# A change to a kernel

A Trainium2 kernel in raw Bass. Each change is traced through the code before it is run; then its result is given, and at the end why.

## The inputs

From the reference program:

~~~python
kernel_name = 'mk_adaln_ffn_d2_seqx_r8_c5d1bc'
~~~

The reference program's inputs, by name, type and shape:

~~~text
x: float32 [64, 32, 512]
cond_128: float32 [64, 128]
fside_S_0: float32 [32]
L0_cond_W0: float32 [128, 128]
L0_cond_b0: float32 [128]
L0_cond_W1: float32 [128, 128]
L0_cond_b1: float32 [128]
L0_cond_W2: float32 [128, 8]
L0_cond_b2: float32 [8]
L0_cond_weight: float32 [8, 32, 32, 1]
L0_cond_bias_k: float32 [8, 32]
L0_ffn_gate_w: float32 [8, 512]
L0_ffn_base_w: float32 [512, 512]
L0_ffn_base_b: float32 [512]
L0_ffn_lora_A: float32 [8, 16, 512]
L0_ffn_lora_B: float32 [8, 512, 16]
L1_cond_weight: float32 [32, 8, 9]
L1_cond_c_weight: float32 [32, 128]
L1_ffn_router_w: float32 [4, 512]
L1_ffn_A: float32 [4, 16, 512]
L1_ffn_B: float32 [4, 512, 16]
~~~

## The kernel

This version passes the check below. Parts that the changes do not touch are left out, as marked.

~~~python
from contextlib import ExitStack
import concourse.bass as bass
from concourse import mybir
F32 = mybir.dt.float32
F32R = mybir.dt.float32r
ALU = mybir.AluOpType
ACT = mybir.ActivationFunctionType
AX_X = mybir.AxisListType.X
def two_layer_mixer(nc: bass.Bass, x, cond, fside, W0, b0, W1, b1, W2, b2, mix_w, mix_b,
                    gate_w, base_w, base_b, lora_A, lora_B, conv_w, ctx_w, router_w, A1, B1, out):
    P = 128
    NB, C, D = x.shape
    TT = NB * C // P
    BT = P // C
    TG = 4
    G = TT // TG
    DC = D // P
    CD = cond.shape[1]
    K0 = W2.shape[1]
    E0, R, _ = lora_A.shape
    ER0 = E0 * R
    LG = ER0 + E0
    E1 = router_w.shape[0]
    ER1 = E1 * R
    PJ = ER1 + E1
    CI, TAPS = conv_w.shape[1:]
    PAD = TAPS // 2
    TA = 5
    TB = TAPS - TA
# ... lines 30 to 34 left out
    with ExitStack() as ctx:
        def sb(name, shape, dt=F32):
            return ctx.enter_context(nc.sbuf_tensor(name, shape, dt))
        def sem(name):
            return ctx.enter_context(nc.semaphore(name))
# ... lines 40 to 55 left out
        mixb_s = sb("mixb_s", [K0, BT, C])
# ... lines 57 to 79 left out
        attT = sb("attT", [K0, NB])
        mixT = sb("mixT", [P, TT, P])
        mixbias = sb("mixbias", [P, TT])
# ... lines 83 to 92 left out
        a1_rows = nc.dram_tensor("a1_rows", [2, PAD + D + PAD, PJ], F32, kind="Internal").ap()
# ... lines 94 to 104 left out
        xr = sb("xr", [P, TG, D])
        xb = sb("xb", [P, TG, D])
        c0f = sb("c0f", [P, TG, D])
        c0h = sb("c0h", [P, TG, D], F32R)
# ... lines 109 to 121 left out
        mwT = sb("mwT", [P, TG * P], F32R)
        def gate_tiles(n, e):
            return dict(top=sb(f"top{n}", [P, TG]), above=sb(f"above{n}", [P, TG, e, 2, e]),
                        eq=sb(f"eq{n}", [P, TG, e, e]), rank=sb(f"rank{n}", [P, TG, e]),
                        dif=sb(f"dif{n}", [P, TG, e]), ex=sb(f"ex{n}", [P, TG, e]),
                        kept=sb(f"kept{n}", [P, TG, e]), tot=sb(f"tot{n}", [P, TG]),
                        inv=sb(f"inv{n}", [P, TG]), w=sb(f"w{n}", [P, TG, e]))
        gate0 = gate_tiles(0, E0)
        gate1 = gate_tiles(1, E1)
        ps = ctx.enter_context(nc.psum_tensor("ps", [P, 8, 512], F32))
        TP0, TP1, ZA, ZB, PR, Y = 0, 1, 2, 3, 4, 5
        MISC = 3
        y_bank = [Y, Y + 1, Y + 2, Y]
        def z_banks(t, l0):
            return (ZA, ZB) if l0 or t % 2 else (Y, Y + 1)
        def d_bank(t, l0):
            return ZA + t % 2 if l0 else ZA + t if t < 2 else Y + t - 2
        consts = sem("consts")
        const_step = sem("const_step")
        in_cond, in_w0, in_b0, in_w1, in_b1, in_w2, in_b2, in_mixw, in_mixb = (
            sem(f"in_{n}") for n in ("cond", "w0", "b0", "w1", "b1", "w2", "b2", "mixw", "mixb"))
        in_base = [sem(f"in_base{c}") for c in range(DC)]
        in_lg, in_baseb, in_lb, in_conv, in_ctx, in_fside, in_a1, in_b1e = (
            sem(f"in_{n}") for n in ("lg", "baseb", "lb", "conv", "ctx", "fside", "a1", "b1e"))
        x_in = [sem(f"x_in{t}") for t in range(TG)]
        out_done = [sem(f"out_done{t}") for t in range(TG)]
        condT_mm, condT_ok, h1_mm, h1_ok, h2_mm, h2_ok, att_mm = (
            sem(n) for n in ("condT_mm", "condT_ok", "h1_mm", "h1_ok", "h2_mm", "h2_ok", "att_mm"))
        att_max, att_exp, att_inv, att_ok, att3_zero, attT_mm, att3_hi, att3_ok, attT_ok = (
            sem(n) for n in ("att_max", "att_exp", "att_inv", "att_ok", "att3_zero", "attT_mm",
                             "att3_hi", "att3_ok", "attT_ok"))
        mixw3_zero, mixw3_hi, mixw3_ok, warm_ok, lgT_mm, lg_ok = (
            sem(n) for n in ("mixw3_zero", "mixw3_hi", "mixw3_ok", "warm_ok", "lgT_mm", "lg_ok"))
        mixb_mm, mixb_ok, ctx_mm, ctx_ok, mixw_mm, mixw_a, mixw_v = (
            sem(n) for n in ("mixb_mm", "mixb_ok", "ctx_mm", "ctx_ok", "mixw_mm", "mixw_a", "mixw_v"))
        sum_mm, sum_ok, mix_zero, tap_ok, pad_ok = (
            sem(n) for n in ("sum_mm", "sum_ok", "mix_zero", "tap_ok", "pad_ok"))
        inner_ok, a1_out, in_pj, lgc_ok, pjc_ok, rows_ok, diag_ok = (
            sem(n) for n in ("inner_ok", "a1_out", "in_pj", "lgc_ok", "pjc_ok", "rows_ok", "diag_ok"))
        prep_mm, prep_hi, prep_ok = sem("prep_mm"), sem("prep_hi"), sem("prep_ok")
        c0_mm, c0_full, c0_hi, c0_lo, lg_mm, lg_out = (
            sem(n) for n in ("c0_mm", "c0_full", "c0_hi", "c0_lo", "lg_mm", "lg_out"))
        gate0_step, dif0_ok, ex0_ok, lw_ok, lwT_mm, lwT_hi, lwT_lo = (
            sem(n) for n in ("gate0_step", "dif0_ok", "ex0_ok", "lw_ok", "lwT_mm", "lwT_hi", "lwT_lo"))
# ... lines 166 to 174 left out
        def lg_unit(c0):
            moves = []
            for n, c in enumerate((c0, c0 + 1)):
                moves.append((n * LG, la_s[:, c * P:(c + 1) * P]))
                moves.append((n * LG + ER0, gw_s[:, c * P:(c + 1) * P]))
            return dict(need=[(in_lg, 32)], moves=moves, n=2 * LG,
                        full=lgT[:, c0:c0 + 2, :].rearrange("p c e -> p (c e)"))
        def base_unit(c):
            return dict(need=[(in_base[c], 16)], n=D, hi=base_h[:, c, :], lo=base_l[:, c, :],
                        moves=[(o * P, base_s[:, o, c * P:(c + 1) * P]) for o in range(DC)])
        def ctxw_unit():
            return dict(need=[(in_ctx, 16)], moves=[(0, ctxw_s[:, :])], full=ctxwT[:, :], n=P)
        def lb_unit():
            return dict(need=[(inner_ok, 1)], n=D, hi=lb_h[:, :], lo=lb_l[:, :], spread=DC,
                        moves=[(o * P, lb_s[:, o, :, :].rearrange("p e r -> p (e r)")) for o in range(DC)])
        def a1_unit():
            return dict(need=[(in_a1, 32)], n=DC * PJ, hi=a1T[:, 0, :, :].rearrange("p c e -> p (c e)"),
                        lo=a1T[:, 1, :, :].rearrange("p c e -> p (c e)"),
                        moves=[(c * PJ, a1_s[:, c * P:(c + 1) * P]) for c in range(DC)])
        def tap_unit(k0, k1):
            return dict(need=[(tap_ok, TAPS)], n=(k1 - k0) * P,
                        hi=tap_h[:, k0:k1, :].rearrange("p k e -> p (k e)"),
                        lo=tap_l[:, k0:k1, :].rearrange("p k e -> p (k e)"),
                        moves=[((k - k0) * P, tapm[:, k, :]) for k in range(k0, k1)])
        def b1e_unit():
            return dict(need=[(inner_ok, 3)], n=D, hi=b1e_h[:, :], lo=b1e_l[:, :], spread=DC,
                        moves=[(o * P, b1e_s[:, o, :, :, :].rearrange("p a e r -> p (a e r)"))
                               for o in range(DC)])
        lg_units = [lg_unit(0), lg_unit(2)]
        for u, bank in zip(lg_units, (TP0, ZA)):
            u["bank"], u["src"] = bank, ps[:, bank, 0:u["n"]]
        units = [a1_unit()] + [base_unit(c) for c in range(DC)] + [ctxw_unit(), lb_unit()]
        N2 = len(units)
        units += [tap_unit(k, k + 3) for k in range(0, TAPS, 3)] + [b1e_unit()]
        N1 = len(units)
        PREP_BANKS = (TP1, ZA, Y, Y + 2, Y + 1, TP1, ZA, TP1, ZA, TP1, ZA)
        for n, u in enumerate(units):
            u["bank"] = PREP_BANKS[n]
            before = [m for m in range(n) if units[m]["bank"] == u["bank"]]
            u["after"] = before[-1] + 1 if before else 0
            u["his"] = sum("hi" in v for v in units[:n + 1])
            u["src"] = ps[:, u["bank"], 0:u["n"]]
            if "spread" in u:
                u["src"] = u["src"].rearrange("p (o q) -> p q o", o=u["spread"])
                u["hi"], u["lo"] = (v.rearrange("p (q o) -> p q o", o=u["spread"]) for v in (u["hi"], u["lo"]))
        assert N2 == 7 and N1 == len(PREP_BANKS)
        shares = [[0, 1, 2, "lg_sum"], [3, "base_rows"], [4, 5, "pj_c", "base_rows"], [6, "base_rows"]]
        FIRST = 2
        def copy_mix_blocks(copy, quads, tiles):
            for q in quads:
                for j in range(BT):
                    src = ps[q * C:(q + 1) * C, PR, :].rearrange("p (m n) -> p m n", n=NB)[:, :, j:NB:BT][:, :, tiles]
                    last = copy(mixT[j * C:(j + 1) * C, tiles, j * C + q:(j + 1) * C:BT], src.rearrange("p m n -> p n m"))
            return last
        def mw_half(where, half, a):
            rows = slice(half * ER1, (half + 1) * ER1)
            if where is ps:
                return ps[rows, TP1, 0:TG // 2 * P].rearrange("p (q n) -> p q n", n=P)
            return mwT[rows, :].rearrange("p (q a n) -> p q a n", a=2, n=P)[:, :, a, :]
        block = ctx.enter_context(nc.Block())
        @block.sync
        def _(sp):
            def load_x(g, t):
                sp.dma_start(xr[:, t, :], x_h[g, t]).then_inc(x_in[t], 16)
            def refill(g):
                for t in range(TG):
                    sp.wait_ge(c0_mm, TG * (g - 1) + t + 1)
                    sp.wait_ge(xb_ok, TG * (g - 1) + t + 1)
                    load_x(g, t)
            def store(g):
                for t in range(TG):
                    sp.wait_ge(out_ok, TG * (g + 1) + t + 1)
                    sp.dma_start(out_h[g, t], outb[:, t, :]).then_inc(out_done[t], 16)
# ... lines 248 to 259 left out
            load_x(0, 0)
            sp.dma_start(mixb_s[:, :, :], mix_b.unsqueeze(1).to_broadcast([K0, BT, C])).then_inc(in_mixb, 16)
            for c in range(DC):
                sp.dma_start(base_s[:, :, c * P:(c + 1) * P],
                             base_w.rearrange("(o p) d -> p o d", p=P)[:, :, c * P:(c + 1) * P]).then_inc(in_base[c], 16)
            load_x(0, 1)
            sp.dma_start(ctxw_s[:, :], ctx_w.partition_broadcast(BT)).then_inc(in_ctx, 16)
            load_x(0, 2)
            sp.dma_start(lb_in, lora_B.rearrange("e (p o) r -> p e (o r)", p=P)).then_inc(in_lb, 16)
            load_x(0, 3)
            sp.dma_start(conv_s[:, :, :], conv_w.partition_broadcast(BT)).then_inc(in_conv, 16)
            sp.dma_start(fside_s[:, :], fside.rearrange("(p a) -> p a", a=1).partition_broadcast(BT)).then_inc(in_fside, 16)
            sp.dma_start(b1e_in, B1.rearrange("e (p o) r -> p e (o r)", p=P)).then_inc(in_b1e, 16)
            sp.wait_ge(pad_ok, 1)
            for row in (0, PAD + D):
                sp.dma_start(a1_rows[:, row:row + PAD, :].rearrange("h r e -> r h e"), a1_pad[:, :, :]).then_inc(a1_out, 16)
            sp.wait_ge(prep_ok, 1)
            for h in range(2):
                sp.dma_start(a1_rows[h, PAD:PAD + D, :].rearrange("(c p) e -> p c e", p=P),
# ... lines 279 to 294 left out
        def _(pool):
# ... lines 296 to 303 left out
            nc.gpsimd.memset(att3[:, :, :], 0.0).then_inc(att3_zero, 1)
            nc.gpsimd.memset(mixT[:, :, :], 0.0).then_inc(mix_zero, 1)
            nc.gpsimd.memset(lower[:, :, :], 1.0).then_inc(const_step, 1)
            pool.wait_ge(const_step, 2)
# ... lines 308 to 335 left out
            def bias_x(i, t):
                pool.wait_ge(x_in[t], 16 * (i + 1))
                pool.wait_ge(bias_ok, TG * i + t + 1)
                nc.gpsimd.tensor_tensor(xb[:, t, :], xb[:, t, :], xr[:, t, :], ALU.add).then_inc(xb_step, 1)
                pool.wait_ge(xb_step, TG * i + t + 1)
                nc.gpsimd.tensor_tensor(xb[:, t, :], xb[:, t, :], baseb_s[:, :], ALU.add).then_inc(xb_ok, 1)
            def context(p, after):
                if after:
                    pool.wait_ge(pj_ok, p)
                nc.gpsimd.tensor_tensor(pj_ctx[:, :, :], pj_sum[:, :].unsqueeze(1).to_broadcast([P, TG, PJ]),
                                        ctxbias[:, bass.ds(TG * p, TG)].unsqueeze(2).to_broadcast([P, TG, PJ]),
                                        ALU.mult).then_inc(pj_ctx_ok, 1)
# ... lines 348 to 358 left out
        def _(act):
            def prep(n):
                u = units[n]
                if "hi" in u:
                    act.wait_ge(prep_mm, n + 1)
                    nc.scalar.activation(u["hi"], u["src"], ACT.Copy).then_inc(prep_hi, 1)
            act.wait_ge(warm_ok, 1)
            nc.scalar.activation(warm[:, :], warm[:, :], ACT.Gelu)
            act.wait_ge(in_b0, 16)
            act.wait_ge(h1_mm, 1)
            nc.scalar.activation(h1T[:, :], ps[:, MISC, 0:NB], ACT.Gelu, bias=b0_s[:, :]).then_inc(h1_ok, 1)
            act.wait_ge(in_b1, 16)
            act.wait_ge(h2_mm, 1)
            nc.scalar.activation(h2T[:, :], ps[:, MISC, 0:NB], ACT.Gelu, bias=b1_s[:, :]).then_inc(h2_ok, 1)
            act.wait_ge(att_max, 1)
            nc.scalar.activation(att_e[:, :], ps[0:NB, Y, 0:K0], ACT.Exp, bias=att_m[:, :],
                                 accum_out=att_s[:, :]).then_inc(att_exp, 1)
            for n, u in enumerate(lg_units):
                act.wait_ge(lgT_mm, n + 1)
                nc.scalar.activation(u["full"], u["src"], ACT.Copy).then_inc(lg_ok, 1)
            act.wait_ge(mixw_mm, 1)
            act.wait_ge(mix_zero, 1)
            for tiles in (slice(0, TG), slice(TG, TT)):
                copy_mix_blocks(nc.scalar.copy, (0, 1), tiles).then_inc(mixw_a, 1)
            def late_step(n, t=None):
                if n == "lg_sum":
                    act.wait_ge(sum_mm, 1)
                    nc.scalar.activation(lg_sum[:, :], ps[:, MISC, 0:LG], ACT.Copy).then_inc(sum_ok, 1)
                elif n == "pj_sum":
                    act.wait_ge(sum_mm, 3)
                    nc.scalar.activation(pj_sum[:, :], ps[:, MISC, 0:PJ], ACT.Copy).then_inc(sum_ok, 1)
                elif n == "base_rows":
                    for c in range(DC):
                        act.wait_ge(in_base[c], 16)
                    for o in range(*((t - 1, t) if t < TG - 1 else (t - 1, DC))):
                        nc.scalar.activation(xb[:, o, :], base_s[:, o, :], ACT.Copy,
                                             accum_out=base_rows[:, o:o + 1]).then_inc(rows_ok, 1)
                elif n == "base_sum":
                    act.wait_ge(sum_mm, 2)
                    nc.scalar.activation(base_sum[:, :], ps[:, MISC, 0:D], ACT.Copy).then_inc(sum_ok, 1)
                elif n != "pj_c":
                    prep(n)
            def bias_term(i, t):
                nc.scalar.activation(xb[:, t, :], base_sum[:, :], ACT.Copy,
                                     scale=mixbias[:, bass.ds(TG * i + t, 1)]).then_inc(bias_ok, 1)
            def keep_x1(i, t):
                act.wait_ge(out_ok, TG * (i - 1) + t + 1)
                act.wait_ge(x1_ok, TG * (i - 1) + t + 1)
                nc.scalar.activation(x1p[:, t, :], x1[:, t, :], ACT.Copy).then_inc(x1p_ok, 1)
            def phase1(i, l0, l1, shares=None):
                p = i - 1
                for t in range(TG):
                    if l0:
                        act.wait_ge(c0_mm, TG * i + t + 1)
                        nc.scalar.activation(c0f[:, t, :], ps[:, TP0, :], ACT.Copy).then_inc(c0_full, 1)
                        nc.scalar.activation(c0h[:, t, :], ps[:, TP0, :], ACT.Copy).then_inc(c0_hi, 1)
                    for n in (shares[t] if shares else ()):
                        late_step(n, t)
                    if l1:
                        if t + 1 < TG:
                            act.wait_ge(x1T_mm, TG * p + t + 2)
                            nc.scalar.activation(x1Th[:, (t + 1) % 2, :], ps[:, TP1, :], ACT.Copy).then_inc(x1T_hi, 1)
                        za, zb = z_banks(t, l0)
                        act.wait_ge(za_mm, TG * p + t + 1)
                        nc.scalar.activation(zh[:, t, 0:TA, :].rearrange("p k e -> p (k e)"),
                                             ps[:, za, 0:TA * PJ], ACT.Copy).then_inc(za_hi, 1)
                        act.wait_ge(zb_mm, TG * p + t + 1)
                        nc.scalar.activation(zh[:, t, TA:TAPS, :].rearrange("p k e -> p (k e)"),
                                             ps[:, zb, 0:TB * PJ], ACT.Copy).then_inc(zb_hi, 1)
                        keep_x1(i, t)
                        if l0:
                            bias_term(i, t)
            def phase2(i, l0, l1):
                if l0:
                    act.wait_ge(dif0_ok, i + 1)
                    nc.scalar.activation(gate0["ex"][:, :, :], gate0["dif"][:, :, :], ACT.Exp).then_inc(ex0_ok, 1)
                if not l1:
                    late_step("base_sum")
                    act.wait_ge(mixb_ok, 1)
                    act.wait_ge(sum_ok, 2)
                    bias_term(0, 0)
                if l1:
                    act.wait_ge(dif1_ok, i)
                    nc.scalar.activation(gate1["ex"][:, :, :], gate1["dif"][:, :, :], ACT.Exp).then_inc(ex1_ok, 1)
                if l0:
                    act.wait_ge(lwT_mm, i + 1)
                    nc.scalar.activation(lwTh[:, :], ps[:, TP0, :], ACT.Copy).then_inc(lwT_hi, 1)
                if not l1:
                    for n in range(N2, N2 + 2):
                        prep(n)
                    for t in range(1, TG - 1):
                        bias_term(0, t)
                    late_step("pj_sum")
                    for n in range(N2 + 2, N1):
                        prep(n)
                    bias_term(0, TG - 1)
                if l1:
                    act.wait_ge(mwT_mm, i)
                    for a in range(2):
                        nc.scalar.activation(mw_half(mwT, 0, a), mw_half(ps, a, a), ACT.Copy).then_inc(mwT_hi, 1)
                if l0:
                    act.wait_ge(x1T_mm, TG * i + 1)
                    nc.scalar.activation(x1Th[:, 0, :], ps[:, TP1, :], ACT.Copy).then_inc(x1T_hi, 1)
            phase1(0, True, False, shares)
            phase2(0, True, False)
# ... lines 464 to 469 left out
        def _(dve):
            def prep(n):
                u = units[n]
                if "hi" in u:
                    dve.wait_ge(prep_hi, u["his"])
                    nc.vector.tensor_tensor(u["lo"], u["src"], u["hi"].bitcast(F32), ALU.subtract).then_inc(prep_ok, 1)
                else:
                    dve.wait_ge(prep_mm, n + 1)
                    nc.vector.tensor_copy(u["full"], u["src"]).then_inc(prep_ok, 1)
            dve.wait_ge(condT_mm, 1)
            nc.vector.tensor_copy(condT[:, :], ps[:, MISC, 0:NB]).then_inc(condT_ok, 1)
            dve.wait_ge(in_mixw, 16)
            dve.wait_ge(mixw3_zero, 1)
# ... lines 483 to 494 left out
                                    att_r[:, 0:1], None, ALU.mult).then_inc(att_ok, 1)
            dve.wait_ge(attT_mm, 1)
            nc.vector.tensor_copy(att3T[0:64 + K0, :], ps[0:64 + K0, MISC, 0:NB]).then_inc(att3_hi, 1)
            dve.wait_ge(att3_hi, 1)
            nc.vector.tensor_tensor(att3T[32:32 + K0, :], ps[32:32 + K0, MISC, 0:NB],
                                    att3T[32:32 + K0, :].bitcast(F32), ALU.subtract).then_inc(att3_ok, 1)
            nc.vector.tensor_copy(attT[:, :], ps[0:K0, MISC, 0:NB]).then_inc(attT_ok, 1)
            dve.wait_ge(lg_ok, 2)
            nc.vector.reduce_sum(lg_c[:, :], lgT[:, :, :].rearrange("p c e -> p e c"), AX_X).then_inc(lgc_ok, 1)
            dve.wait_ge(mixw_mm, 1)
            dve.wait_ge(mix_zero, 1)
            for tiles in (slice(0, TG), slice(TG, TT)):
                copy_mix_blocks(nc.vector.tensor_copy, (2, 3), tiles).then_inc(mixw_v, 1)
            dve.wait_ge(mixb_mm, 1)
            for j in range(BT):
                last = nc.vector.tensor_copy(mixbias[j * C:(j + 1) * C, :], ps[j * C:(j + 1) * C, Y + 1, j:NB:BT])
            last.then_inc(mixb_ok, 1)
            dve.wait_ge(consts, 4)
            dve.wait_ge(mixb_ok, 1)
            def gates(i, g, logits, e, scale, step_sem, dif_ok, ex_ok, n0, out_w):
                count = [0]
                def step(ins):
                    count[0] += 1
                    ins.then_inc(step_sem, 1)
                    dve.wait_ge(step_sem, n0 + count[0])
                per_f = logits.unsqueeze(2).to_broadcast([P, TG, e, e])
                per_e = logits.unsqueeze(3).to_broadcast([P, TG, e, e])
                above = g["above"]
                nc.vector.reduce_max(g["top"][:, :], logits, AX_X)
                nc.vector.tensor_tensor(g["eq"][:, :, :, :], per_f, per_e, ALU.is_equal)
                step(nc.vector.tensor_tensor(above[:, :, :, 0, :], per_f, per_e, ALU.is_gt))
# ... lines 526 to 540 left out
            GATE_STEPS = 7
            def minus_hi(lo, bank, hi):
                return nc.vector.tensor_tensor(lo, bank, hi.bitcast(F32), ALU.subtract)
            def late_step(n):
                if n == "ctx":
                    dve.wait_ge(ctx_mm, 1)
                    dve.wait_ge(in_fside, 16)
                    for j in range(BT):
                        rows = slice(j * C, (j + 1) * C)
                        last = nc.vector.tensor_scalar(ctxbias[rows, :], ps[rows, PR, j:NB:BT],
                                                       fside_s[rows, 0:1], None, ALU.add)
                    last.then_inc(ctx_ok, 1)
                elif n == "pj_c":
                    dve.wait_ge(prep_ok, 1)
                    nc.vector.reduce_sum(pj_c[:, :], a1T[:, :, :, :].bitcast(F32).rearrange("p h c e -> p e (h c)"),
                                         AX_X).then_inc(pjc_ok, 1)
                elif n not in ("base_rows", "lg_sum"):
                    prep(n)
            def phase1(i, l0, l1, shares=None):
                p = i - 1
                for t in range(TG):
                    if l0:
                        dve.wait_ge(c0_hi, TG * i + t + 1)
                        minus_hi(c0l[:, t, :], c0f[:, t, :], c0h[:, t, :]).then_inc(c0_lo, 1)
                    if l1:
                        if t + 1 < TG:
                            dve.wait_ge(x1T_hi, TG * p + t + 2)
                            minus_hi(x1Tl[:, (t + 1) % 2, :], ps[:, TP1, :], x1Th[:, (t + 1) % 2, :]).then_inc(x1T_lo, 1)
                        za, zb = z_banks(t, l0)
                        dve.wait_ge(za_hi, TG * p + t + 1)
                        minus_hi(zl[:, t, 0:TA, :].rearrange("p k e -> p (k e)"), ps[:, za, 0:TA * PJ],
                                 zh[:, t, 0:TA, :].rearrange("p k e -> p (k e)")).then_inc(za_lo, 1)
                        dve.wait_ge(zb_hi, TG * p + t + 1)
                        minus_hi(zl[:, t, TA:TAPS, :].rearrange("p k e -> p (k e)"), ps[:, zb, 0:TB * PJ],
                                 zh[:, t, TA:TAPS, :].rearrange("p k e -> p (k e)")).then_inc(zb_lo, 1)
                    if l0:
                        dve.wait_ge(lg_mm, TG * i + t + 1)
                        if shares and t == 0:
                            dve.wait_ge(sum_ok, 1)
                        nc.vector.scalar_tensor_tensor(out=lgs[:, t, :], in0=lg_sum[:, :],
                                                       scalar=mixbias[:, bass.ds(TG * i + t, 1)],
                                                       in1=ps[:, PR, 0:LG], op0=ALU.mult, op1=ALU.add).then_inc(lg_out, 1)
                    for n in (shares[t] if shares else ()):
                        late_step(n)
            def phase2(i, l0, l1):
                p = i - 1
                if l0:
                    dve.wait_ge(lg_out, TG * (i + 1))
                    gates(i + 1, gate0, lgs[:, :, ER0:LG], E0, SCALE0, gate0_step, dif0_ok, ex0_ok,
                          GATE_STEPS * i, None)
                    nc.vector.tensor_tensor(lw[:, :, :].rearrange("p t (e r) -> p t e r", r=R),
                                            lgs[:, :, 0:ER0].rearrange("p t (e r) -> p t e r", r=R),
                                            gate0["w"][:, :, :].unsqueeze(3).to_broadcast([P, TG, E0, R]),
                                            ALU.mult).then_inc(lw_ok, 1)
                if l1:
                    dve.wait_ge(pj_mm, i)
                    dve.wait_ge(pj_ctx_ok, i)
                    nc.vector.tensor_tensor(pj[:, :, :], ps[:, PR, 0:TG * PJ].rearrange("p (t e) -> p t e", e=PJ),
                                            pj_ctx[:, :, :], ALU.add).then_inc(pj_ok, 1)
                    dve.wait_ge(pj_ok, i)
                    gates(i, gate1, pj[:, :, ER1:PJ], E1, SCALE1, gate1_step, dif1_ok, ex1_ok,
                          GATE_STEPS * p, None)
                    nc.vector.tensor_tensor(mw[:, :, :].rearrange("p t (e r) -> p t e r", r=R),
                                            pj[:, :, 0:ER1].rearrange("p t (e r) -> p t e r", r=R),
                                            gate1["w"][:, :, :].unsqueeze(3).to_broadcast([P, TG, E1, R]),
                                            ALU.mult).then_inc(mw_ok, 1)
                if l0:
                    dve.wait_ge(lwT_hi, i + 1)
                    minus_hi(lwTl[:, :], ps[:, TP0, :], lwTh[:, :]).then_inc(lwT_lo, 1)
                    if not l1:
                        for n in (*range(N2, N2 + 2), "ctx", *range(N2 + 2, N1)):
                            late_step(n)
                def make_x1(t):
                    dve.wait_ge(y_mm, TG * i + t + 1)
                    dve.wait_ge(xb_ok, TG * i + t + 1)
                    if l1:
                        dve.wait_ge(x1p_ok, TG * p + t + 1)
                    nc.vector.tensor_tensor(x1[:, t, :], ps[:, y_bank[t], :], xb[:, t, :], ALU.add).then_inc(x1_ok, 1)
                def make_out(t):
                    bank = d_bank(t, l0)
                    dve.wait_ge(d_mm, TG * p + t + 1)
                    dve.wait_ge(x1p_ok, TG * p + t + 1)
                    dve.wait_ge(out_done[t], 16 * i)
                    nc.vector.tensor_tensor(outb[:, t, :], ps[:, bank, :], x1p[:, t, :], ALU.add).then_inc(out_ok, 1)
                if l0:
                    for t in range(TG - 1):
                        make_x1(t)
                if l1:
                    for a in range(2):
                        dve.wait_ge(mwT_hi, 2 * p + a + 1)
                        minus_hi(mw_half(mwT, 1, a), mw_half(ps, a, a), mw_half(mwT, 0, a)).then_inc(mwT_lo, 1)
                    make_out(0)
                    make_out(1)
                if l0:
                    dve.wait_ge(x1T_hi, TG * i + 1)
                    minus_hi(x1Tl[:, 0, :], ps[:, TP1, :], x1Th[:, 0, :]).then_inc(x1T_lo, 1)
                if l0:
                    make_x1(TG - 1)
                if l1:
                    make_out(2)
                    make_out(3)
            dve.sem_inc(out_ok, TG)
            phase1(0, True, False, shares)
            phase2(0, True, False)
            with nc.vector.Fori(1, G) as i:
                phase1(i, True, True)
                phase2(i, True, True)
            phase1(G, False, True)
            phase2(G, False, True)
        @block.tensor
        def _(pe):
            def prep(n):
                u = units[n]
                for s, v in u["need"]:
                    pe.wait_ge(s, v)
                if u["after"]:
                    pe.wait_ge(prep_ok, u["after"])
                elif u["bank"] == Y + 1:
                    pe.wait_ge(mixb_ok, 1)
                transposes(u).then_inc(prep_mm, 1)
            def transposes(u):
                for col, src in u["moves"]:
                    rows, cols = src.shape
                    last = nc.tensor.transpose(ps[0:cols, u["bank"], col:col + rows], src, ident[0:rows, 0:rows])
                return last
            def keep_busy(bank, n):
                for _ in range(n):
                    nc.tensor.matmul(ps[:, bank, 0:2 * P], ones_r[:, :], ones_r[:, :].unsqueeze(1).to_broadcast([P, 2, P]), start=True, stop=True)
            pe.wait_ge(consts, 3)
            keep_busy(Y + 2, 7)
            pe.wait_ge(in_cond, 16)
            nc.tensor.transpose(ps[:, MISC, 0:NB], cond_s[:, :], ident[0:NB, 0:NB]).then_inc(condT_mm, 1)
            keep_busy(Y + 2, 2)
            pe.wait_ge(in_w0, 16)
            pe.wait_ge(condT_ok, 1)
            nc.tensor.matmul(ps[:, MISC, 0:NB], w0_s[:, :], condT[:, :], start=True, stop=True).then_inc(h1_mm, 1)
            keep_busy(Y + 2, 4)
            pe.wait_ge(in_w1, 16)
            pe.wait_ge(h1_ok, 1)
            nc.tensor.matmul(ps[:, MISC, 0:NB], w1_s[:, :], h1T[:, :], start=True, stop=True).then_inc(h2_mm, 1)
            keep_busy(Y + 2, 4)
            pe.wait_ge(consts, 2)
            pe.wait_ge(in_b2, 16)
            nc.tensor.matmul(ps[0:NB, Y, 0:K0], ones[0:1, 0:NB], b2_s[:, :], start=True, stop=False)
            pe.wait_ge(in_w2, 16)
            pe.wait_ge(h2_ok, 1)
            nc.tensor.matmul(ps[0:NB, Y, 0:K0], h2T[:, :], w2_s[:, :], start=False, stop=True).then_inc(att_mm, 1)
            keep_busy(Y + 2, 8)
            pe.wait_ge(att_ok, 1)
            nc.tensor.transpose(ps[0:96, MISC, 0:NB], att3[:, :, :].rearrange("b n k -> b (n k)"),
                                ident[0:NB, 0:NB]).then_inc(attT_mm, 1)
            pe.wait_ge(in_lg, 32)
            for u in lg_units:
                transposes(u).then_inc(lgT_mm, 1)
            keep_busy(Y + 2, 3)
            pe.wait_ge(mixw3_ok, 1)
            pe.wait_ge(mixw3_hi, 2)
            pe.wait_ge(att3_ok, 1)
            for m in range(C * C // P):
                last = nc.tensor.matmul(ps[:, PR, m * NB:(m + 1) * NB], mixw3[0:64 + K0, m * P:(m + 1) * P],
                                        att3T[0:64 + K0, :], start=True, stop=True)
            last.then_inc(mixw_mm, 1)
            pe.wait_ge(in_mixb, 16)
            pe.wait_ge(attT_ok, 1)
            nc.tensor.matmul(ps[:, Y + 1, 0:NB], mixb_s[:, :, :].rearrange("k j o -> k (j o)"), attT[:, :],
                             start=True, stop=True).then_inc(mixb_mm, 1)
            pe.wait_ge(lg_ok, 2)
            for n in range(FIRST):
                prep(n)
            pe.wait_ge(mixw_a, 1)
            pe.wait_ge(mixw_v, 1)
            def hi_lo(dst, stationary, moving, start=True, stop=True):
                n = len(stationary)
                for c in range(n):
                    (sh, sl), (mh, ml) = stationary[c], moving[c]
                    nc.tensor.matmul(dst, sh, mh, start=start and c == 0, stop=False)
                    end = stop and c == n - 1
                    last = nc.tensor.matmul(dst, sh, ml, start=False, stop=end and sl is None)
                    if sl is not None:
                        last = nc.tensor.matmul(dst, sl, mh, start=False, stop=end)
                return last
            def transpose_x1(t):
                for c in range(DC):
                    last = nc.tensor.transpose(ps[:, TP1, c * P:(c + 1) * P], x1[:, t, c * P:(c + 1) * P], ident[:, :])
                last.then_inc(x1T_mm, 1)
            def project_x1(t, bank, k0, k1):
                s = t % 2
                cols = [slice(c * P, (c + 1) * P) for c in range(DC)]
                return hi_lo(ps[:, bank, 0:(k1 - k0) * PJ],
                             [(x1Th[:, s, c], x1Tl[:, s, c]) for c in cols],
                             [(pj_h[:, c, k0:k1, :].rearrange("p k e -> p (k e)"),
                               pj_l[:, c, k0:k1, :].rearrange("p k e -> p (k e)")) for c in range(DC)])
            def base(t):
                cols = [slice(c * P, (c + 1) * P) for c in range(DC)]
                hi_lo(ps[:, y_bank[t], :], [(c0h[:, t, c], c0l[:, t, c]) for c in cols],
                      [(base_h[:, c, :], base_l[:, c, :]) for c in range(DC)], stop=False)
            def experts0(t):
                cols = slice(t * P, (t + 1) * P)
                hi_lo(ps[:, y_bank[t], :], [(lwTh[:, cols], lwTl[:, cols])], [(lb_h[:, :], lb_l[:, :])],
                      start=False).then_inc(y_mm, 1)
            def experts1(t, bank):
                cols = slice(t * P, (t + 1) * P)
                nc.tensor.matmul(ps[:, bank, :], mwT[:, cols], b1e_h[:, :], start=True, stop=False)
                nc.tensor.matmul(ps[:, bank, :], mwT[:, cols], b1e_l[:, :], start=False,
                                 stop=True).then_inc(d_mm, 1)
            def late_step(n):
                if n == "lg_sum":
                    pe.wait_ge(lgc_ok, 1)
                    nc.tensor.matmul(ps[:, MISC, 0:LG], ones[:, :], lg_c[:, :], start=True, stop=True).then_inc(sum_mm, 1)
                elif n == "pj_sum":
                    pe.wait_ge(pjc_ok, 1)
                    pe.wait_ge(sum_ok, 2)
                    nc.tensor.matmul(ps[:, MISC, 0:PJ], ones[:, :], pj_c[:, :], start=True, stop=True).then_inc(sum_mm, 1)
                elif n == "base_sum":
                    pe.wait_ge(diag_ok, 1)
                    pe.wait_ge(sum_ok, 1)
                    nc.tensor.matmul(ps[:, MISC, 0:D], ones[:, :], base_diag.rearrange("p o q -> p (o q)"),
                                     start=True, stop=True).then_inc(sum_mm, 1)
                elif n == "ctx":
                    pe.wait_ge(prep_ok, N2 - 1)
                    pe.wait_ge(lg_out, TG)
                    nc.tensor.matmul(ps[:, PR, 0:NB], ctxwT[:, :], condT[:, :], start=True, stop=True).then_inc(ctx_mm, 1)
                elif n not in ("base_rows", "pj_c") and n >= FIRST:
                    prep(n)
            def phase1(i, l0, l1, shares=None):
                p = i - 1
                for t in range(TG):
                    if l0:
                        pe.wait_ge(x_in[t], 16 * (i + 1))
                        if t:
                            pe.wait_ge(c0_hi, TG * i + t)
                        for c in range(DC):
                            last = nc.tensor.matmul(ps[:, TP0, c * P:(c + 1) * P], xr[:, t, c * P:(c + 1) * P],
                                                    mixT[:, bass.ds(TG * i + t, 1), :].rearrange("p a o -> p (a o)"),
                                                    start=True, stop=True)
                        last.then_inc(c0_mm, 1)
                    for n in (shares[t] if shares else ()):
                        late_step(n)
                    if l1:
                        pe.wait_ge(x1T_lo, TG * p + t + 1)
                        if t + 1 < TG:
                            transpose_x1(t + 1)
                        za, zb = z_banks(t, l0)
                        if not l0 and t == 0:
                            pe.wait_ge(x1_ok, TG * i)
                        elif t <= (0 if l0 else 1):
                            pe.wait_ge(out_ok, TG * p + 3)
                        elif l0:
                            pe.wait_ge(za_lo, TG * p + t)
                        else:
                            pe.wait_ge(za_lo, TG * p + t - 1)
                        project_x1(t, za, 0, TA).then_inc(za_mm, 1)
                        if t <= (0 if l0 else 1):
                            if l0 or t:
                                pe.wait_ge(out_ok, TG * p + 4)
                        elif l0:
                            pe.wait_ge(zb_lo, TG * p + t)
                        else:
                            pe.wait_ge(zb_lo, TG * p + t - 1)
                        project_x1(t, zb, TA, TAPS).then_inc(zb_mm, 1)
                    if l0:
                        pe.wait_ge(c0_full, TG * i + t + 1)
                        if t:
                            pe.wait_ge(lg_out, TG * i + t)
                        elif shares:
                            pe.wait_ge(mixw_a, 2)
                            pe.wait_ge(mixw_v, 2)
                        for c in range(DC):
                            last = nc.tensor.matmul(ps[:, PR, 0:LG], c0f[:, t, c * P:(c + 1) * P], lgT[:, c, :],
                                                    start=c == 0, stop=c == DC - 1)
                        last.then_inc(lg_mm, 1)
            def phase2(i, l0, l1):
                p = i - 1
                if l0:
                    pe.wait_ge(c0_lo, TG * i + 1)
                    base(0)
                if l1:
                    if l0:
                        pe.wait_ge(lg_out, TG * (i + 1))
                    for ready, taps in ((za_lo, range(TA)), (zb_lo, range(TA, TAPS))):
                        pe.wait_ge(ready, TG * i)
                        last = hi_lo(ps[:, PR, 0:TG * PJ], [(tap_h[:, k, :], tap_l[:, k, :]) for k in taps],
                                     [(zh[:, :, k, :], zl[:, :, k, :]) for k in taps],
                                     start=ready is za_lo, stop=ready is zb_lo)
                    last.then_inc(pj_mm, 1)
                    if not l0:
                        keep_busy(TP0, 28)
                if l0:
                    pe.wait_ge(c0_lo, TG * i + 2)
                    base(1)
                    if not l1:
                        late_step("base_sum")
                    pe.wait_ge(lw_ok, i + 1)
                    for t in range(TG):
                        last = nc.tensor.transpose(ps[:, TP0, t * P:(t + 1) * P], lw[:, t, :], ident[:, :])
                    last.then_inc(lwT_mm, 1)
                    if not l1:
                        prep(N2)
                        prep(N2 + 1)
                    pe.wait_ge(c0_lo, TG * i + 3)
                    base(2)
                    if not l1:
                        late_step("pj_sum")
                        late_step("ctx")
                    if not l1:
                        prep(N2 + 2)
                        prep(N2 + 3)
                    pe.wait_ge(lwT_lo, i + 1)
                    for t in range(TG - 1):
                        experts0(t)
                if l1:
                    pe.wait_ge(mw_ok, i)
                    for q in range(TG // 2):
                        last = nc.tensor.transpose(ps[:, TP1, q * P:(q + 1) * P],
                                                   mw[:, 2 * q:2 * q + 2, :].rearrange("p a e -> p (a e)"), ident[:, :])
                    last.then_inc(mwT_mm, 1)
                    if not l0:
                        keep_busy(TP0, 10)
                if l0:
                    pe.wait_ge(c0_lo, TG * i + 4)
                    pe.wait_ge(x1_ok, TG * i + 1)
                    base(3)
                if l1:
                    for t in range(2):
                        pe.wait_ge(mwT_lo, 2 * p + t + 1)
                        experts1(t, d_bank(t, l0))
                if l0:
                    transpose_x1(0)
                    experts0(3)
                if l1:
                    for t in (2, 3):
                        if l0:
                            pe.wait_ge(out_ok, TG * i + t - 1)
                        experts1(t, d_bank(t, l0))
            phase1(0, True, False, shares)
            pe.wait_ge(prep_ok, N2 - 2)
            phase2(0, True, False)
            pe.wait_ge(prep_ok, N1)
            pe.wait_ge(ctx_ok, 1)
            pe.wait_ge(sum_ok, 3)
            pe.wait_ge(in_pj, 32)
            with nc.tensor.Fori(1, G) as i:
                phase1(i, True, True)
                phase2(i, True, True)
            phase1(G, False, True)
            phase2(G, False, True)
_INS = ["x", "cond_128", "fside_S_0", "L0_cond_W0", "L0_cond_b0", "L0_cond_W1", "L0_cond_b1", "L0_cond_W2",
        "L0_cond_b2", "L0_cond_weight", "L0_cond_bias_k", "L0_ffn_gate_w", "L0_ffn_base_w", "L0_ffn_base_b",
        "L0_ffn_lora_A", "L0_ffn_lora_B", "L1_cond_weight", "L1_cond_c_weight", "L1_ffn_router_w",
        "L1_ffn_A", "L1_ffn_B"]
_OUTS = [((64, 32, 512), "float32")]
def kernel(**inputs):
# ... lines 893 to 898 left out
    for name in _INS:
        a = _np.ascontiguousarray(inputs[name])
        arrays[f"in_{name}_dram"] = a
        args.append(nc.dram_tensor(f"in_{name}_dram", a.shape, _mybir.dt.from_np(a.dtype), kind="ExternalInput").ap())
    for i, (shape, dtype) in enumerate(_OUTS):
        dt = _mybir.dt.from_np(_np.dtype(dtype))
        args.append(nc.dram_tensor(f"out_{i}_dram", shape, dt, kind="ExternalOutput").ap())
# ... lines 906 to 909 left out
~~~

## The check

Each version is built for the chip and then run in the instruction-level simulator with its race detector on. The run must end, and the outputs must be finite and agree with the reference within bounds. A version can fail by a data race, a semaphore race, a deadlock, NaN or inf, wrong values, a read of memory that it has not written, or a refusal by the build. The simulator fills memory that was never written with NaN and refuses most reads of bytes that still belong to an earlier tile.

## Change 1, to the kernel above

~~~diff
--- before.py
+++ after.py
@@ -134,6 +134,8 @@
         y_bank = [Y, Y + 1, Y + 2, Y]
         def z_banks(t, l0):
             return (ZA, ZB) if l0 or t % 2 else (Y, Y + 1)
+        def c0_bank(t, l1):
+            return TP0 if l1 else t % 2
         def d_bank(t, l0):
             return ZA + t % 2 if l0 else ZA + t if t < 2 else Y + t - 2
         consts = sem("consts")
@@ -207,7 +209,7 @@
         N2 = len(units)
         units += [tap_unit(k, k + 3) for k in range(0, TAPS, 3)] + [b1e_unit()]
         N1 = len(units)
-        PREP_BANKS = (TP1, ZA, Y, Y + 2, Y + 1, TP1, ZA, TP1, ZA, TP1, ZA)
+        PREP_BANKS = (ZA, Y, Y + 1, Y + 2, ZA, Y, Y + 1, TP1, ZA, TP1, ZA)
         for n, u in enumerate(units):
             u["bank"] = PREP_BANKS[n]
             before = [m for m in range(n) if units[m]["bank"] == u["bank"]]
@@ -410,8 +412,8 @@
                 for t in range(TG):
                     if l0:
                         act.wait_ge(c0_mm, TG * i + t + 1)
-                        nc.scalar.activation(c0f[:, t, :], ps[:, TP0, :], ACT.Copy).then_inc(c0_full, 1)
-                        nc.scalar.activation(c0h[:, t, :], ps[:, TP0, :], ACT.Copy).then_inc(c0_hi, 1)
+                        nc.scalar.activation(c0f[:, t, :], ps[:, c0_bank(t, l1), :], ACT.Copy).then_inc(c0_full, 1)
+                        nc.scalar.activation(c0h[:, t, :], ps[:, c0_bank(t, l1), :], ACT.Copy).then_inc(c0_hi, 1)
                     for n in (shares[t] if shares else ()):
                         late_step(n, t)
                     if l1:
@@ -507,7 +509,7 @@
                 copy_mix_blocks(nc.vector.tensor_copy, (2, 3), tiles).then_inc(mixw_v, 1)
             dve.wait_ge(mixb_mm, 1)
             for j in range(BT):
-                last = nc.vector.tensor_copy(mixbias[j * C:(j + 1) * C, :], ps[j * C:(j + 1) * C, Y + 1, j:NB:BT])
+                last = nc.vector.tensor_copy(mixbias[j * C:(j + 1) * C, :], ps[j * C:(j + 1) * C, MISC, j:NB:BT])
             last.then_inc(mixb_ok, 1)
             dve.wait_ge(consts, 4)
             dve.wait_ge(mixb_ok, 1)
@@ -655,8 +657,6 @@
                     pe.wait_ge(s, v)
                 if u["after"]:
                     pe.wait_ge(prep_ok, u["after"])
-                elif u["bank"] == Y + 1:
-                    pe.wait_ge(mixb_ok, 1)
                 transposes(u).then_inc(prep_mm, 1)
             def transposes(u):
                 for col, src in u["moves"]:
@@ -702,7 +702,7 @@
             last.then_inc(mixw_mm, 1)
             pe.wait_ge(in_mixb, 16)
             pe.wait_ge(attT_ok, 1)
-            nc.tensor.matmul(ps[:, Y + 1, 0:NB], mixb_s[:, :, :].rearrange("k j o -> k (j o)"), attT[:, :],
+            nc.tensor.matmul(ps[:, MISC, 0:NB], mixb_s[:, :, :].rearrange("k j o -> k (j o)"), attT[:, :],
                              start=True, stop=True).then_inc(mixb_mm, 1)
             pe.wait_ge(lg_ok, 2)
             for n in range(FIRST):
@@ -746,6 +746,7 @@
             def late_step(n):
                 if n == "lg_sum":
                     pe.wait_ge(lgc_ok, 1)
+                    pe.wait_ge(mixb_ok, 1)
                     nc.tensor.matmul(ps[:, MISC, 0:LG], ones[:, :], lg_c[:, :], start=True, stop=True).then_inc(sum_mm, 1)
                 elif n == "pj_sum":
                     pe.wait_ge(pjc_ok, 1)
@@ -762,20 +763,26 @@
                     nc.tensor.matmul(ps[:, PR, 0:NB], ctxwT[:, :], condT[:, :], start=True, stop=True).then_inc(ctx_mm, 1)
                 elif n not in ("base_rows", "pj_c") and n >= FIRST:
                     prep(n)
+            def mix(i, t, first):
+                pe.wait_ge(x_in[t], 16 * (i + 1))
+                if first and t > 1:
+                    pe.wait_ge(c0_hi, t - 1)
+                elif not first and t:
+                    pe.wait_ge(c0_hi, TG * i + t)
+                for c in range(DC):
+                    last = nc.tensor.matmul(ps[:, c0_bank(t, not first), c * P:(c + 1) * P], xr[:, t, c * P:(c + 1) * P],
+                                            mixT[:, bass.ds(TG * i + t, 1), :].rearrange("p a o -> p (a o)"),
+                                            start=True, stop=True)
+                last.then_inc(c0_mm, 1)
             def phase1(i, l0, l1, shares=None):
                 p = i - 1
                 for t in range(TG):
-                    if l0:
-                        pe.wait_ge(x_in[t], 16 * (i + 1))
-                        if t:
-                            pe.wait_ge(c0_hi, TG * i + t)
-                        for c in range(DC):
-                            last = nc.tensor.matmul(ps[:, TP0, c * P:(c + 1) * P], xr[:, t, c * P:(c + 1) * P],
-                                                    mixT[:, bass.ds(TG * i + t, 1), :].rearrange("p a o -> p (a o)"),
-                                                    start=True, stop=True)
-                        last.then_inc(c0_mm, 1)
+                    if l0 and (t == 0 or not shares):
+                        mix(i, t, shares)
                     for n in (shares[t] if shares else ()):
                         late_step(n)
+                    if shares and t + 1 < TG:
+                        mix(i, t + 1, shares)
                     if l1:
                         pe.wait_ge(x1T_lo, TG * p + t + 1)
                         if t + 1 < TG:
@@ -814,6 +821,8 @@
                 if l0:
                     pe.wait_ge(c0_lo, TG * i + 1)
                     base(0)
+                    if not l1:
+                        pe.wait_ge(prep_ok, N2)
                 if l1:
                     if l0:
                         pe.wait_ge(lg_out, TG * (i + 1))
@@ -835,6 +844,7 @@
                         last = nc.tensor.transpose(ps[:, TP0, t * P:(t + 1) * P], lw[:, t, :], ident[:, :])
                     last.then_inc(lwT_mm, 1)
                     if not l1:
+                        pe.wait_ge(c0_hi, TG)
                         prep(N2)
                         prep(N2 + 1)
                     pe.wait_ge(c0_lo, TG * i + 3)
~~~

### Trace

1. The hunks, in order.
   - `c0_bank(t, l1)`: new helper, giving TP0 (bank 0) in the loop and `t % 2` (banks 0 and 1) in the first pass.
   - `PREP_BANKS`: units 0..10 now sit in banks 2, 5, 6, 7, 2, 5, 6, 1, 2, 1, 2. Before, they sat in 1, 2, 5, 7, 6, 1, 2, 1, 2, 1, 2.
   - ACT `phase1`: `c0f` and `c0h` read `c0_bank(t, l1)`.
   - DVE `mixbias` copies read MISC (bank 3) instead of Y+1 (bank 6).
   - PE `prep`: the `mixb_ok` wait for bank Y+1 is removed.
   - PE mixb matmul: its destination moves to MISC.
   - PE `lg_sum`: gains a wait on `mixb_ok`.
   - PE `mix`: the c0 matmuls move into a function, and in the first pass tile t+1 is issued before the lg matmuls of tile t.
   - PE `phase2`: gains `prep_ok, N2` after `base(0)`, and `c0_hi, TG` before `prep(N2)`.

2. Constants. The units are a1 (0), base chunks (1 to 4), ctxw (5), lb (6), three tap units (7 to 9) and b1e (10). This agrees with `N2 == 7` and eleven entries, so TAPS is 9. The computed `after` values are 0, 0, 0, 0 for units 0 to 3; 1 for unit 4 (bank 2); 2 for unit 5 (bank 5); 3 for unit 6 (bank 6); 0 for unit 7 (bank 1); 5 for unit 8; 8 for unit 9; 9 for unit 10. DVE alone raises `prep_ok`, in unit order, so value k means units 0..k-1 have been drained.

3. mixb in MISC. Could its matmul overwrite attT while that is still being read? The DVE readers are the `att3T` copy (`att3_hi`), the subtract (`att3_ok`) and the `attT` copy (`attT_ok`). PE waits `att3_ok` and `attT_ok`, and DVE waits `att3_hi` before the subtract. The next writer of MISC is `lg_sum`, which now has `pe.wait_ge(mixb_ok, 1)` before it. The increment is on the last of four in-order DVE copies, a strict FIFO engine per the Trainium skill's PSUM page. Closed. The output is still 128 partitions by NB columns of one bank, and DVE may read PSUM.

4. Could the new `mixb_ok` wait deadlock? Before it PE has issued `mixw_mm` and `mixb_mm`. DVE reaches the copies after `lg_ok`, `mixw_mm`, `mix_zero` and `mixb_mm`, none of which needs `lg_sum`. Closed.

5. First tenants of the new banks. Unit 0 in bank 2 follows the second lg unit; `pe.wait_ge(lg_ok, 2)` stands before `prep(0)`. Unit 1 in bank 5 follows the attention logits, which ACT reads in the Exp, followed by `att_exp`. PE waits `att_ok` earlier; the DVE chain producing it is partly left out, but `att_ok` is on the multiply by `att_r`. Unit 2 in bank 6 has no earlier tenant now that mixb has moved, so the removed wait guarded nothing left. Unit 3 in bank 7 follows only PE's own `keep_busy`.

6. `mix` in the first pass. `first` is the shares list, so `c0_bank(t, not first)` gives 0, 1, 0, 1, which matches ACT with `l1` False. In the loop `first` is None, so both sides give bank 0.
   - t=0: bank 0, last read by the lg unit and covered by `lg_ok` 2.
   - t=1: bank 1, with no earlier tenant.
   - t=2: waits `c0_hi` 1, so both ACT copies of tile 0 are done.
   - t=3: waits `c0_hi` 2, so tile 1 is done.
   In the loop, `c0_hi, TG * i + t` is unchanged. `x_in[1..3]` loads are issued on the sync queue before its `pad_ok` wait, so the earlier mixes do not wait on their own results. Tiles 0..3 of `mixT` are covered by `mixw_a` 1 and `mixw_v` 1. Closed.

7. Are the first-pass `prep_ok` waits reachable? At t=2 PE needs `prep_ok` 1 for unit 4 and 2 for unit 5; DVE drains units 0, 1 and 2 in its t=0, after `lg_mm` 1 and `sum_ok` 1. PE has issued units 0..2, `lg_sum` and the t=0 lg matmuls by then. At t=3, unit 6 needs `prep_ok` 3. No cycle is visible.

8. Entry to `phase2(0, True, False)`. PE runs `pe.wait_ge(prep_ok, N2 - 2)`, which is 5, then `pe.wait_ge(c0_lo, 1)`, then `base(0)`, which writes `ps[:, y_bank[0], :]`, bank Y = 5, all 512 columns. Who last used bank 5? Unit 5: PE transposes `ctxw_s` into columns 0..127 of bank 5 at t=2, and DVE reads them with `nc.vector.tensor_copy(u["full"], u["src"]).then_inc(prep_ok, 1)`, the sixth increment. A wait for 5 covers units 0..4 only.

9. Does any other wait order that DVE copy before `base(0)`? DVE at t=2 issues lgs (`lg_out` 3), unit 4 (`prep_ok` 5), unit 5 (`prep_ok` 6), `pj_c`; at t=3 it gives `c0_lo` 4 and `lg_out` 4, then unit 6. PE's waits after transposing unit 5 are:
   - `c0_hi` 2 in `mix(0, 3)`;
   - `c0_full` 3 and `lg_out` 2;
   - for unit 6, `inner_ok` 1 and `prep_ok` 3;
   - `c0_full` 4 and `lg_out` 3;
   - then `prep_ok` 5 and `c0_lo` 1.
   The strongest DVE fact is `prep_ok` 5, the increment just before the copy. ACT's `c0_full` 4 carries nothing later from DVE: ACT's printed waits in this pass are `c0_mm`, `prep_mm`, `sum_mm` and `in_base`, and unit 5 has no "hi" for ACT. The line raising `inner_ok` is left out; it is the readiness of `lb_s`, and no printed line ties it to unit 5's copy.

10. Does the added `pe.wait_ge(prep_ok, N2)` cover it? It sits after `base(0)` in PE's program, so it orders unit 6 (bank 6) before `base(1)`, but not unit 5 before `base(0)`. Under the old bank list, unit 5 sat in bank 1 and bank 5 held unit 2, which the wait of 5 did cover. Now the first `start=True` matmul of `base(0)` can overwrite bank 5 while DVE reads ctxw, or before it does. The PSUM page of the Trainium skill calls a TensorE write with a VectorE read of one bank and quadrant at once a collision.

11. Remaining places. `base(1)` in bank 6 follows `prep_ok` 7. The lw transposes into bank 0 follow `lw_ok`, which DVE gives after its wait on `c0_hi` 4. `prep(7)` in bank 1 follows `c0_hi` 4. `prep(8)` in bank 2 waits `prep_ok` 5. `base(2)` in bank 7 follows unit 3's drain. The wait for `prep_ok` 7 can be met, since DVE's t=3 needs only `c0_hi` 4, `lg_mm` 4, ACT's unit 6 and work PE has already issued. No further fault is found.

12. Weighing. One fault stands: PE's `base(0)` write of bank 5 is not ordered after DVE's read of unit 5 from the same bytes. The missing order holds on every schedule, although actual overlap depends on timing. Wrong `ctxwT` values would only be a consequence of it. The forecast is a data race on PSUM bank 5 at the start of the first `phase2`.

Verdict before the run: it fails with a data race (chance of passing: 6 in 100).

### Result

The version failed with a data race.

~~~text
PsumBankConflict: PSUM bank conflict (core 0): PE WRITE(ps) and the earlier DVE READ(ps) both use PSUM bank 5, partitions 0-31, and nothing orders them: the earlier instruction is DVE instruction #43 and engine PE is only synchronized with DVE instructions through #42.
Prior Instruction I-630 : DVE TensorCopy wait:S[prep_mm]>=6 out=[dt.float32@ctxwT_set:[[128, 128], [1, 128]]] in=[dt.float32@ps_set+2560:[[4096, 128], [1, 128]]]  update:S[prep_ok]++1
Current Instruction I-1124 :  PE Matmult wait:S[c0_lo]>=1 out=[dt.float32@ps_set+2560:[[4096, 128], [1, 512]]] in=[dt.float32r@base_h_set:[[2048, 128], [1, 512]], dt.float32r@c0h_set:[[2048, 128], [1, 128]]] start_tensor_calc=True stop_tensor_calc=False tile_size=(128, 128) tile_position=(0, 0) 
~~~

## Trying a fix

Steps 8 to 10 found this fault. PE's I-1124, waiting `c0_lo` 1, is the first matmul of `base(0)`; DVE's I-630 is unit 5's copy. PE's wait for `prep_ok` 5 stops at DVE #42, and the copy is #43. The wait must count 6, `N2 - 1`.

~~~diff
--- before.py
+++ after.py
@@ -884,5 +884,5 @@
                         experts1(t, d_bank(t, l0))
             phase1(0, True, False, shares)
-            pe.wait_ge(prep_ok, N2 - 2)
+            pe.wait_ge(prep_ok, N2 - 1)
             phase2(0, True, False)
             pe.wait_ge(prep_ok, N1)
~~~

The sixth `prep_ok` increment sits on unit 5's copy, so PE cannot write bank 5 before that read ends. DVE needs only `prep_mm` 6 and earlier work there, all issued by PE before this wait, so no cycle arises. Unit 6 in bank 6 stays covered by `prep_ok, N2` before `base(1)`. The remaining risk is a second fault, hidden by this stop, in a later bank reuse or a left-out line. Chance of passing: 90 in 100.

The patched version passed the check.

The run confirms that waiting for `N2 - 1` closes the race, in the simulator only; the patched version was not run on a chip. The patch cures the fault and keeps the whole change. It gives up only the freedom to start `base(0)` before unit 5's copy ends. Moving `pe.wait_ge(prep_ok, N2)` ahead of `base(0)` would also do, but would hold `base(0)` for unit 6 as well.

## Why change 1 failed

A writer of a reused PSUM bank must be ordered after every earlier read of it by another engine in the same quadrant, for example by waiting for the increment on the last reading instruction, or for a later increment of that engine that implies it. In the original kernel bank 5 held unit 2, drained at the third `prep_ok` increment, so a wait for five was enough.

A run on a chip could go wrong too. The Trainium skill's PSUM page says that such a collision mostly gives the reader wrong data. How often the two would overlap on a chip was not measured.

The trace in hindsight. Steps 8 to 10 decided it; steps 8 and 10 hold, and so does the conclusion of step 9. The list of PE's waits in step 9 leaves out the `x_in[3]` wait in `mix(0, 3)`, which the load of tile 3 raises and which says nothing of DVE's copy. Step 5 rested partly on the left-out DVE chain to `att_ok`, and step 9 on the left-out line that raises `inner_ok`. The message settles the latter, since nothing ordered the copy before `base(0)`. The patched version's pass supports, in the simulator, the closures in steps 3 to 7 and 11.

To carry over. When a change reassigns PSUM banks among numbered units, recompute for each later writer of a bank which unit now drains last from it, and compare that unit's increment with the fixed count the writer waits for, including whether an added wait stands before or after the write.
